# A change to a kernel

A Trainium2 kernel in Tile for eight cores. Each change is traced through the code before it is run; then its result is given, and at the end why.

## The inputs

From the reference program:

~~~python
kernel_name = 'mk_seq_postln_d1_jaxref_r4_49c945'
_drawn_inputs = setup_float32
def setup_float32(seed: int=0):
    np.random.seed(seed)
    _w = jnp.asarray
    def _L0_attn_setup():
        import jax, jax.numpy as jnp
        import numpy as np
        DIM_MODEL = 512
        DQK = 64
        DV = 64
        NUM_HEADS = 32
        NUM_GROUPS = 8
        H_PER_G = NUM_HEADS // NUM_GROUPS
        ROPE_THETA = 10000.0
        RMS_EPS = 1e-06
        def _rope(x):
            d = x.shape[-1]
            s = x.shape[-2]
            inv_freq = 1.0 / ROPE_THETA ** (jnp.arange(0, d, 2, dtype=jnp.float32) / d)
            ang = jnp.arange(s, dtype=jnp.float32)[:, None] * inv_freq[None, :]
            cos, sin = (jnp.cos(ang), jnp.sin(ang))
            x1, x2 = (x[..., :d // 2], x[..., d // 2:])
            return jnp.concatenate([x1 * cos - x2 * sin, x2 * cos + x1 * sin], axis=-1)
        key = jax.random.key(0)
        k1, k2, k3 = jax.random.split(key, 3)
        b, s = (2, 512)
        concat = NUM_HEADS * DQK + NUM_GROUPS * (DQK + DV)
        x = jax.random.normal(k1, (b, s, DIM_MODEL), dtype=jnp.float32)
        w_in = jax.random.normal(k2, (concat, DIM_MODEL), dtype=jnp.float32) * DIM_MODEL ** (-0.5)
        w_out = jax.random.normal(k3, (DIM_MODEL, NUM_HEADS * DV), dtype=jnp.float32) * (NUM_HEADS * DV) ** (-0.5)
        rms_w = jnp.ones((DIM_MODEL,), dtype=jnp.float32)
        return {'x': x, 'w_in': w_in, 'w_out': w_out, 'rms_w': rms_w}
    _L0_attn_in = _L0_attn_setup()
    def _L0_ffn_setup():
        import jax, jax.numpy as jnp
        import numpy as np
        def ternary_quantize(t, threshold, scale):
            return jnp.where(t > threshold, scale, jnp.where(t < -threshold, -scale, 0.0)).astype(t.dtype)
        key = jax.random.key(0)
        k1, k2, k3 = jax.random.split(key, 3)
        B, S, D = (4, 1024, 512)
        x = jax.random.normal(k1, (B, S, D), dtype=jnp.float32)
        weight = jax.random.normal(k2, (D, D), dtype=jnp.float32) * 0.02
        rram_variation = jax.random.normal(k3, (D, D), dtype=jnp.float32) * 0.05
        return {'x': x, 'weight': weight, 'rram_variation': rram_variation}
    _L0_ffn_in = _L0_ffn_setup()
    _d = {'L0_attn_x': _L0_attn_in['x'], 'L0_attn_w_in': _L0_attn_in['w_in'], 'L0_attn_w_out': _L0_attn_in['w_out'], 'L0_attn_rms_w': _L0_attn_in['rms_w'], 'L0_ffn_weight': _L0_ffn_in['weight'], 'L0_ffn_rram_variation': _L0_ffn_in['rram_variation']}
    _x0 = _d['L0_attn_x']
    _d['L0_attn_x'] = jax.random.normal(jax.random.fold_in(jax.random.key(0), 1), (2, 1024, 512), dtype=_x0.dtype)
    del _x0
    return _d
def setup_float32(seed=0):
    import zlib
    import numpy as np
    out = dict(_drawn_inputs(seed))
    spreads = {'L0_attn_rms_w': (1.0, 0.2)}
    factors = {}
    for name, (base, spread) in spreads.items():
        noise = np.random.default_rng([zlib.crc32(name.encode()), seed]).standard_normal(out[name].shape)
        drawn = base * np.exp(spread * noise) if base else spread * noise
        out[name] = jnp.asarray(drawn.astype(out[name].dtype))
    for name, factor in factors.items():
        out[name] = (out[name] * factor).astype(out[name].dtype)
    return out
def setup_inputs():
    return {k: jnp.asarray(v).astype(jnp.bfloat16) for k, v in setup_float32(0).items()}
~~~

## The kernel

This version passes the check below. Lines that stand in the diff are not repeated here, as marked.

~~~python
import numpy as np
import ml_dtypes
# ... lines 3 to 8 stand in the diff
BF = mybir.dt.bfloat16
F32 = mybir.dt.float32
bf16 = ml_dtypes.bfloat16
def input_shard_spec():
    return {
        "L0_attn_x": ("core_a", None, None),
        "L0_attn_w_out": (None, ("core_b", "hbm")),
    }
def _peer(arm, r):
    lg = arm.logical - arm.logical % 8 + r
    ph = logical_to_physical_core_id(lg, arm.node_id_4, trn_type="TRN2")
    pa = PhysicalAddress.from_phys(ph, node_id=arm.node_id_4)
    return pa, get_dma_mask_from_physical(int(arm) % 128, ph)
def _pick(mask, lo, n):
    e = [k for k in range(16) if mask >> k & 1]
    return sum(1 << k for k in e[lo:lo + n])
def _tables():
    d, s = 64, 1024
    inv = 1.0 / 10000.0 ** (np.arange(0, d, 2, dtype=np.float32) / d)
    ang = np.arange(s, dtype=np.float32)[:, None] * inv[None, :].astype(np.float32)
    cos, sin = np.cos(ang).T, np.sin(ang).T
    c = np.concatenate([cos] * 4, 0)
    sn = np.concatenate([-sin, sin, -sin, sin], 0)
    ident = np.eye(128, dtype=np.float32)
    rot = np.zeros((128, 128), np.float32)
# ... lines 34 to 40 stand in the diff
    x, w_in, w_out = ins["L0_attn_x"], ins["L0_attn_w_in"], ins["L0_attn_w_out"]
    rms_w, fw, fv = ins["L0_attn_rms_w"], ins["L0_ffn_weight"], ins["L0_ffn_rram_variation"]
    out = outs[0]
    tcos, tsin, tmat, tpair = _tables()
    dcos = nc.inline_tensor(tcos, name="tcos")
    dsin = nc.inline_tensor(tsin, name="tsin")
    dmat = nc.inline_tensor(tmat, name="tmat")
    dpair = nc.inline_tensor(tpair, name="tpair")
    def mm(o, l, r, start, stop):
        nc.tensor.matmul(o, lhsT=l, rhs=r, start=start, stop=stop, skip_group_check=True)
    with (
        tc.tile_pool(name="const", bufs=1) as cp,
        tc.tile_pool(name="work", bufs=2) as wp,
        tc.tile_pool(name="psS", bufs=2, space=bass.MemoryType.PSUM) as psS,
        tc.tile_pool(name="psO", bufs=2, space=bass.MemoryType.PSUM) as psO,
        tc.tile_pool(name="psM", bufs=2, space=bass.MemoryType.PSUM) as psM,
        tc.manual_schedule(engines={ET.PE, ET.Activation, ET.SP, ET.Pool, ET.DVE}),
    ):
        xT = cp.tile([128, 4, 1024], BF, name="xT")
        wraw = cp.tile([128, 4, 768], BF, name="wraw")
        rw = cp.tile([128, 4], BF, name="rw")
        mats = cp.tile([128, 512], BF, name="mats")
        ident, rotm, ident2, half = (mats[:, i * 128:(i + 1) * 128] for i in range(4))
        cosT = cp.tile([128, 1024], BF, name="cosT")
        sinT = cp.tile([128, 1024], BF, name="sinT")
        x0 = cp.tile([128, 2, 512], BF, name="x0")
        nc.scalar.dma_start(out=mats[:], in_=dmat[:, :])
        nc.scalar.dma_start(out=x0[:], in_=x[0, 0:256, :].rearrange("(j p) m -> p j m", p=128))
        sq4 = nc.sync.partition_id() % 4
        nc.sync.dma_start_transpose(out=wraw[:, :, 512:640], in_=w_in[bass.ds(sq4 * 128 + 2048, 128), :])
        nc.sync.dma_start_transpose(out=wraw[:, :, 0:512], in_=w_in[bass.ds(sq4 * 512, 512), :])
        nc.sync.dma_start_transpose(out=wraw[:, :, 640:768], in_=w_in[bass.ds(sq4 * 128 + 2560, 128), :])
        nc.scalar.dma_start(out=rw[:], in_=rms_w[:].rearrange("(k p) -> p k", p=128))
        nc.scalar.dma_start(out=cosT[:, 0:256], in_=dcos[:, 0:256])
        nc.scalar.dma_start(out=sinT[:, 0:256], in_=dsin[:, 0:256])
        nc.scalar.preload_act_table_set("natural_log_exp_and_others")
        for b in range(1, 4):
            nc.sync.dma_start_transpose(out=xT[:, :, b * 256:(b + 1) * 256], in_=x[0, b * 256:(b + 1) * 256, :])
        nc.sync.dma_start(out=cosT[:, 256:1024], in_=dcos[:, 256:1024])
        nc.sync.dma_start(out=sinT[:, 256:1024], in_=dsin[:, 256:1024])
        woT = cp.tile([128, 4, 512], BF, name="woT")
        fT = cp.tile([128, 4, 512], BF, name="fT")
        vT = cp.tile([128, 4, 512], BF, name="vT")
# ... lines 84 to 99 stand in the diff
        nc.vector.memset(eps5[:], 1e-5)
        ln33 = cp.tile([128, 1], F32, name="ln33")
        nc.vector.memset(ln33[:], float(np.log(0.33)))
        ones = cp.tile([128, 128], BF, name="ones")
        nc.vector.memset(ones[:], 1.0)
        zeros = cp.tile([128, 512], BF, name="zeros")
# ... lines 106 to 113 stand in the diff
        oT = cp.tile([128, 4, 1024], BF, name="oT")
        wfT = cp.tile([128, 4, 512], BF, name="wfT")
        rb, cs, s4s, qss, qrs = {}, {}, {}, {}, {}
        def clear(e):
            nc.gpsimd.memset(g[e][:], 0.0)
        def scale_w(f):
            if f in (0, 5):
                o, i = wT[:, f], wraw[:, :, 512 + 128 * (f // 5):640 + 128 * (f // 5)]
                (nc.gpsimd if f == 5 else nc.vector).tensor_tensor(
                    out=o, in0=i, in1=rw[:].unsqueeze(2).to_broadcast([128, 4, 128]), op=OP.mult)
            else:
                (nc.gpsimd if f == 4 else nc.vector).tensor_tensor(out=wT[:, f].rearrange("p k (g d) -> p k g d", g=2),
                                        in0=wraw[:, :, 0:512].rearrange("p k (g h d) -> p h k g d", g=2, h=4)[:, f - 1],
                                        in1=rw[:].unsqueeze(2).unsqueeze(3).to_broadcast([128, 4, 2, 64]), op=OP.mult)
        def prep0(b):
            bs = slice(b * 256, (b + 1) * 256)
            sq = wp.tile([128, 4, 256], BF, name="sq")
            if b == 0:
                pt = psM.tile([128, 4, 256], BF, name="ptx", tag="M")
                for j in range(2):
                    for k in range(4):
                        nc.tensor.transpose(pt[:, k, j * 128:(j + 1) * 128], x0[:, j, k * 128:(k + 1) * 128], ident)
                nc.vector.tensor_copy(out=xT[:, :, bs], in_=pt[:])
                nc.scalar.activation(out=sq[:], in_=pt[:], func=AF.Square)
                s4s[b] = sq
                return
            nc.scalar.activation(out=sq[:], in_=xT[:, :, bs], func=AF.Square)
            s2 = wp.tile([128, 2, 256], BF, name="s2")
            nc.vector.tensor_tensor(out=s2[:], in0=sq[:, 0:2, :], in1=sq[:, 2:4, :], op=OP.add)
            s4 = wp.tile([128, 1, 256], BF, name="s4")
            nc.vector.tensor_tensor(out=s4[:], in0=s2[:, 0:1, :], in1=s2[:, 1:2, :], op=OP.add)
            s4s[b] = s4
        def prep1(b):
            bs = slice(b * 256, (b + 1) * 256)
            s4 = s4s.pop(b)
            nk = s4.shape[1]
            ps = psM.tile([128, 258], F32, name="pss", tag="M")
            for k in range(nk):
                mm(ps[:, 0:256], ones[:], s4[:, k, :], k == 0, k == nk - 1)
            for j in range(2):
                for k in range(nk):
                    mm(ps[:, 256 + j:257 + j], s4[:, k, j * 128:(j + 1) * 128], ones[:, 0:1], k == 0, k == nk - 1)
            lr = wp.tile([128, 258], F32, name="lr")
            nc.scalar.activation(out=lr[:], in_=ps[:], func=AF.Ln, scale=1.0 / 512, bias=eps6[:])
            r = cp.tile([128, 258], F32, name=f"rb{b}")
            nc.scalar.activation(out=r[:], in_=lr[:], func=AF.Exp, scale=-0.5)
            c = cp.tile([128, 2, 256], BF, name=f"cs{b}")
            eng = nc.gpsimd if b else nc.vector
            eng.tensor_tensor(out=c[:, 0, :], in0=cosT[:, bs], in1=r[:, 0:256], op=OP.mult)
            eng.tensor_tensor(out=c[:, 1, :], in0=sinT[:, bs], in1=r[:, 0:256], op=OP.mult)
            rb[b], cs[b] = r, c
        early = {}
        def proj(b, f0, n, part=None):
            bs = slice(b * 256, (b + 1) * 256)
            ps = early.pop(b, None)
            done = int(ps is not None)
            if not done:
                ps = psM.tile([128, 512], F32, name="ps", tag="M")
            for j in range(done, part or n):
                for k in range(4):
                    mm(ps[:, j * 256:(j + 1) * 256], wT[:, f0 + j, k, :], xT[:, k, bs], k == 0, k == 3)
            if part:
                early[b] = ps
                return
            if n == 1:
                for j in range(2):
                    for k in range(4):
                        mm(ps[:, 256 + j * 128:384 + j * 128], xT[:, k, b * 256 + j * 128:b * 256 + (j + 1) * 128],
                           wT[:, 5, k, :], k == 0, k == 3)
            if b not in qss:
                qss[b] = wp.tile([128, 5, 256], BF, name="qs")
            nc.scalar.copy(out=qss[b][:, f0:f0 + n, :], in_=ps[:, 0:n * 256].rearrange("p (j t) -> p j t", j=n))
            if n == 1:
                for j in range(2):
                    nc.vector.tensor_scalar(out=v1[:, 2 * b + j, :, 0:64],
                                            in0=ps[:, 256 + j * 128:384 + j * 128].rearrange("p (g d) -> p g d", g=2),
                                            scalar1=rb[b][:, 256 + j:257 + j], scalar2=None, op0=OP.mult)
        def rotate(b):
            qrs[b] = wp.tile([128, 5, 256], BF, name="qr")
            for i in range(4):
                nc.sync.dma_start(out=qrs[b][32 * i:32 * i + 32], in_=qss[b][32 * (i ^ 1):32 * (i ^ 1) + 32])
        def rope(b, f0, n):
            bs = slice(b * 256, (b + 1) * 256)
            qs = qss[b][:, f0:f0 + n, :]
            if b in qrs:
                pr = qrs[b][:, f0:f0 + n, :]
            else:
                pt = psM.tile([128, 512], F32, name="pr", tag="M")
                mm(pt[:, 0:n * 256], rotm, qs.rearrange("p j t -> p (j t)"), True, True)
                pr = pt[:, 0:n * 256].rearrange("p (j t) -> p j t", j=n)
            c = cs[b]
            cb = c[:, 0, :].unsqueeze(1).to_broadcast([128, n, 256])
            sb = c[:, 1, :].unsqueeze(1).to_broadcast([128, n, 256])
            t1 = wp.tile([128, 5, 256], BF, name="t1")
            nc.vector.tensor_tensor(out=t1[:, 0:n], in0=qs, in1=cb, op=OP.mult)
            t2 = wp.tile([128, 5, 256], BF, name="t2")
            nc.vector.tensor_tensor(out=t2[:, 0:n], in0=pr, in1=sb, op=OP.mult)
            nc.vector.tensor_tensor(out=qk[:, f0:f0 + n, bs], in0=t1[:, 0:n], in1=t2[:, 0:n], op=OP.add)
        fu = {}
        def ffn_weights(i):
            a, step = divmod(i, 5)
            f, o = fT[:, a, :], wfT[:, a, :]
            if step == 0:
                fu[a] = [wp.tile([128, 512], BF, name=n) for n in ("ft", "fu")]
            t, u = fu[a]
            if step == 0:
                nc.vector.tensor_scalar(out=t[:], in0=f, scalar1=0.2, scalar2=None, op0=OP.is_gt)
            elif step == 1:
                nc.vector.tensor_scalar(out=u[:], in0=f, scalar1=-0.2, scalar2=None, op0=OP.is_lt)
            elif step == 2:
                nc.vector.tensor_tensor(out=u[:], in0=u[:], in1=t[:], op=OP.subtract)
            elif step == 3:
                nc.vector.tensor_scalar(out=t[:], in0=vT[:, a, :], scalar1=-1 / 0.6, scalar2=None, op0=OP.mult)
            else:
                nc.vector.tensor_tensor(out=o, in0=u[:], in1=t[:], op=OP.add)
        chunks = ((0, 2), (2, 2), (4, 2), (6, 1), (7, 1))
        its = []
        for c, (b0, nb) in enumerate(chunks):
            for h in range(4):
                if nb == 2:
                    its += [(c, h, (b0, b0 + 1), i == 0, i == c) for i, b0 in enumerate([2 * c] + list(range(0, 2 * c, 2)))]
                else:
                    n0 = b0 - 4
                    its += [(c, h, (b0,) + tuple(range(n0)), True, False), (c, h, tuple(range(n0, b0)), False, True)]
        P, po = {}, {}
        rls = cp.tile([128, 8, 4, 2], F32, name="rls")
        def qk_it(n):
            c, h, kbs, diag, last = its[n]
            b0, nb = chunks[c]
            s = psS.tile([128, 2, 512], F32, name="s", tag="S")
            m = 0
            for j, kb in enumerate(kbs):
                q0 = 128 if kb == b0 + 1 else 0
                w = nb * 128 - q0
                for gg in range(2):
                    sl = slice(64 * gg, 64 * gg + 64)
                    mm(s[:, gg, m:m + w], qk[sl, 0, kb * 128:(kb + 1) * 128],
                       qk[sl, 1 + h, b0 * 128 + q0:(b0 + nb) * 128], True, True)
                m += w
            p = wp.tile([128, 2, 512], BF, name="p", bufs=5)
            nc.scalar.activation(out=p[:, :, 0:m], in_=s[:, :, 0:m], func=AF.Exp, scale=0.125)
            if diag:
                if nb == 2:
                    pd = p[:].rearrange("p g (s q) -> p g s q", s=2)[:, :, :, 0:128]
                    pat = [[0, 2], [0, 2], [1, 128]]
                else:
                    pd, pat = p[:, :, 0:128], [[0, 2], [1, 128]]
                nc.gpsimd.affine_select(out=pd, in_=pd, pattern=pat, base=0,
                                        channel_multiplier=-1, compare_op=OP.is_ge, fill=0.0)
            P[n] = p
        def pv_it(n):
            c, h, kbs, diag, last = its[n]
            b0, nb = chunks[c]
            if diag:
                po[c, h] = psO.tile([128, 2, 2, 65], F32, name="po")
            p = P.pop(n)
            first = diag
            m = 0
            for kb in kbs:
                skip = kb == b0 + 1
                for gg in range(2):
                    for qb in range(skip, nb):
                        col = m + (qb - skip) * 128
                        mm(po[c, h][:, gg, qb, :], p[:, gg, col:col + 128], v1[:, kb, gg, :], first, last)
                        first = False
                m += (nb - skip) * 128
            if last:
                o = po.pop((c, h))
                rl = rls[:, b0:b0 + nb, h, :].rearrange("p q (g o) -> p g q o", o=1)
                nc.vector.reciprocal(out=rl, in_=o[:, :, 0:nb, 64:65])
# ... lines 284 to 291 stand in the diff
            ok = wp.tile([128, 32], F32, name="ok")[:, 0:8 * (b - a)]
            nc.vector.tensor_scalar(out=ok, in0=v, scalar1=SAFE, scalar2=None, op0=OP.is_le)
            nc.vector.scalar_tensor_tensor(out=ok, in0=v, scalar=1 / SAFE, in1=ok, op0=OP.is_ge, op1=OP.mult)
            safe = wp.tile([128, 1], BF, name="safe")
# ... lines 296 to 302 stand in the diff
            ta, tb = parts[i]
            rv = nc.values_load(cnt[0:1, i:i + 1], min_val=0, max_val=128)
            with tc.If(rv < 128, preferred_fallthrough_block=False):
                mask = wraw[:].rearrange("p a b -> p (a b)")[:, 0:1920]
                nc.vector.memset(mask, 0.0)
                nc.gpsimd.affine_select(out=mask, in_=mask, pattern=[[-1, 1920]], base=896, channel_multiplier=1,
                                        compare_op=OP.is_ge, fill=-3e38)
                kz = xT[:, 0:2, :]
                nc.vector.memset(kz, 0.0)
                for gg in range(2):
                    sl = slice(64 * gg, 64 * gg + 64)
                    nc.vector.tensor_copy(out=kz[sl, gg, :], in_=qk[sl, 0, :])
                with tc.For_i(ta, tb, 1) as t:
                    with tc.For_i(0, 4, 1) as h:
                        for gg in range(2):
                            s = psS.tile([128, 1024], F32, name="s", tag="S")
                            for k0 in (0, 512):
                                mm(s[:, k0:k0 + 512], qk[:, bass.ds(h + 1, 1), bass.ds(t * 128, 128)], kz[:, gg, k0:k0 + 512], True, True)
                            sc = wp.tile([128, 1024], F32, name="sc", bufs=1)
                            nc.vector.tensor_tensor(out=sc[:], in0=s[:], in1=mask[:, bass.ds(896 - t * 128, 1024)], op=OP.add)
                            mx = wp.tile([128, 1], F32, name="mx")
                            nc.vector.reduce_max(out=mx[:], in_=sc[:], axis=mybir.AxisListType.X)
                            nc.vector.tensor_scalar(out=mx[:], in0=mx[:], scalar1=-0.125, scalar2=None, op0=OP.mult)
                            pr = wp.tile([128, 1024], BF, name="ps_", bufs=1)
                            l = wp.tile([128, 1], F32, name="l")
                            nc.scalar.activation(out=pr[:], in_=sc[:], func=AF.Exp, scale=0.125, bias=mx[:], accum_out=l[:])
                            pt = psM.tile([128, 8, 128], BF, name="ptl", tag="M")
                            for k in range(8):
                                nc.tensor.transpose(pt[:, k, :], pr[:, k * 128:(k + 1) * 128], ident)
                            pT = wp.tile([128, 8, 128], BF, name="pT", bufs=1)
                            nc.vector.tensor_copy(out=pT[:], in_=pt[:])
                            o = psM.tile([128, 64], F32, name="o", tag="M")
                            for k in range(8):
                                mm(o[:], pT[:, k, :], v1[:, k, gg, 0:64], k == 0, k == 7)
                            nc.vector.reciprocal(out=l[:], in_=l[:])
                            nc.vector.tensor_scalar(out=ob[:, bass.ds(t, 1), bass.ds(h * 64 + gg * 256, 64)], in0=o[:].unsqueeze(1),
                                                    scalar1=l[:], scalar2=None, op0=OP.mult)
                for k in range(4):
                    with tc.For_i(ta, tb, 1) as t:
                        pt = psM.tile([128, 128], BF, name="ptt", tag="M")
                        nc.tensor.transpose(pt[:], ob[:, bass.ds(t, 1), k * 128:(k + 1) * 128], ident)
                        nc.vector.tensor_copy(out=oT[:, k, bass.ds(t * 128, 128)], in_=pt[:])
                with tc.For_i(ta, tb, 1) as t:
                    ps = psM.tile([128, 512], F32, name="pw", tag="M")
                    for k in range(4):
                        mm(ps[:], oT[:, k, bass.ds(t * 128, 128)], woT[:, k, :], k == 0, k == 3)
                    nc.vector.tensor_copy(out=snd[i][:, bass.ds(t - ta, 1), :], in_=ps[:].unsqueeze(1))
        def turn(c, hp, pool=psM, tag="M"):
            b0, nb = chunks[c]
            pt = pool.tile([128, 2, 256], BF, name="pt", tag=tag)
            for gg in range(2):
                for qb in range(nb):
                    o = gg * 256 + hp * 128
# ... lines 356 to 376 stand in the diff
            nv = wp.tile([128, 1], F32, name="nv")
            nc.vector.scalar_tensor_tensor(out=nv[:], in0=m2[:, 0:1], scalar=m2[:, 0:1], in1=m2[:, 1:2],
                                           op0=OP.mult, op1=OP.subtract)
            nc.scalar.activation(out=lv[:], in_=nv[:], func=AF.Ln, scale=-1.0, bias=eps5[:])
            res.extend([m2[:, 0:1], lv])
# ... lines 382 to 388 stand in the diff
                f, arg = t[0], t[1:]
                if f == "q":
                    qk_it(int(arg))
                elif f == "p":
                    pv_it(int(arg))
                elif f in "ABC":
                    proj(int(arg), 2 * "ABC".index(f), 2 if f != "C" else 1)
                elif f in "abc":
                    rope(int(arg), 2 * "abc".index(f), 2 if f != "c" else 1)
                elif f == "R":
                    rotate(int(arg))
                elif f == "r":
                    rope(int(arg), 0, 5)
                elif f == "W":
                    pw = psM.tile([128, 512], F32, name="pw", tag="M")
                    for _ in range(int(arg)):
                        mm(pw[:], ones[:], zeros[:], True, True)
                elif f == "Z":
                    clear(int(arg))
                elif f == "H":
                    with tc.high_priority(offset=int(arg.split(":")[0])):
                        run(arg.split(":")[1].replace(",", " "))
                elif f == "k":
                    proj(int(arg), 0, 2, 1)
                elif t == "L":
                    load_res()
                elif f == "w":
                    scale_w(int(arg))
                elif f == "s":
                    prep0(int(arg))
                elif f == "S":
                    prep1(int(arg))
                elif f == "f":
                    ffn_weights(int(arg))
# ... lines 423 to 436 stand in the diff
                for k in ks:
                    for i, ps in enumerate(go[e, t]):
# ... lines 439 to 445 stand in the diff
                    (nc.scalar.copy if eng[i] == "a" else nc.vector.tensor_copy)(out=snd[e][:, t, i * w:(i + 1) * w], in_=p_[:, 0:w])
            def send(e):
                for arm in tc.SwitchCoreId([ET.Pool]):
                    me = arm.logical % 8
                    tr = []
                    def put(s, d, pa, mask):
# ... lines 452 to 564 stand in the diff
                    go[f"m{e}{t}"] = lambda e=e, t=t: part0(e, t)
# ... lines 566 to 575 stand in the diff
~~~

## The check

Each version is built for the chip and then run in the instruction-level simulator with its race detector on. The run must end, and the outputs must be finite and agree with the reference within bounds. A version can fail by a data race, a semaphore race, a deadlock, NaN or inf, wrong values, a read of memory that it has not written, or a refusal by the build. The simulator fills memory that was never written with NaN and refuses most reads of bytes that still belong to an earlier tile. Tile gives a tile its slot at its first write; tiles of one tag take their slots in the order in which the code first writes them, while other ready work may be reordered; a deadlock over slots is found when the kernel is built.

## Change 1, to the kernel above

~~~diff
--- before.py
+++ after.py
@@ -3,6 +3,9 @@
 from concourse import mybir, bass
 from concourse.libnrt import (PhysicalAddress, get_dma_mask_from_physical, logical_to_physical_core_id)
 ET = mybir.EngineType
+T0 = (0, 512, 768, 896)
+NT = (4, 2, 1, 1)
+NS = (1, 2, 4, 4)
 SAFE = 1e18
 AF = mybir.ActivationFunctionType
 OP = mybir.AluOpType
@@ -34,7 +37,7 @@
     for m in range(128):
         rot[m ^ 32, m] = 1.0
     half = (np.arange(128)[:, None] // 64 == np.arange(128)[None, :] // 64).astype(np.float32)
-    pair = 0.25 * (np.arange(128)[:, None] % 32 == np.arange(128)[None, :] % 32)
+    pair = np.concatenate([(np.arange(128)[:, None] % r == np.arange(128)[None, :] % r) * (r / 128) for r in (64, 32)], 1)
     return c.astype(bf16), sn.astype(bf16), np.concatenate([ident, rot, 2 * ident, half], 1).astype(bf16), pair.astype(np.float32)
 def kernel(tc, ins, outs):
     nc = tc.nc
@@ -84,16 +87,16 @@
         nc.sync.dma_start_transpose(out=woT[:], in_=w_out[:, :])
         nc.sync.dma_start_transpose(out=fT[:], in_=fw[:, :])
         nc.sync.dma_start_transpose(out=vT[:], in_=fv[:, :])
-        pair = cp.tile([128, 128], F32, name="pair")
-        xres = [cp.tile([128, 128 if e == 2 else 512], BF, name=f"xres{e}") for e in range(3)]
+        pair = cp.tile([128, 256], F32, name="pair")
+        xres = [cp.tile([128, 512 // NS[e]], BF, name=f"xres{e}") for e in range(4)]
         def load_res():
             nc.sync.dma_start(out=pair[:], in_=dpair[:, :])
             nc.sync.dma_start(out=xres[0][:], in_=x[0, bass.ds(sq4 * 128, 128), :])
-            for t in range(3):
-                nc.sync.dma_start(out=xres[1][32 * t:32 * t + 32, :], in_=x[0, bass.ds(sq4 * 32 + 512 + 128 * t, 32), :])
-            for o in range(4):
-                nc.sync.dma_start(out=xres[2][32 * o:32 * o + 32, :],
-                                  in_=x[0, bass.ds(sq4 * 32 + 896, 32), o * 128:(o + 1) * 128])
+            for e in range(1, 4):
+                n, w = 128 // NS[e], 512 // NS[e]
+                for o in range(NS[e]):
+                    nc.sync.dma_start(out=xres[e][n * o:n * o + n, :],
+                                      in_=x[0, bass.ds(sq4 * n + T0[e], n), o * w:(o + 1) * w])
         eps6 = cp.tile([128, 1], F32, name="eps6")
         nc.vector.memset(eps6[:], 1e-6)
         eps5 = cp.tile([128, 1], F32, name="eps5")
@@ -106,8 +109,8 @@
         nc.vector.memset(zeros[:], 0.0)
         v1 = cp.tile([128, 8, 2, 65], BF, name="v1")
         nc.vector.memset(v1[:, :, :, 64:65], 1.0)
-        rcv = [cp.tile([128, 4, 128 if e == 2 else 512], BF, name=f"rcv{e}") for e in range(3)]
-        g = [cp.tile([128, (8, 6, 2)[e], 512], BF, name=f"g{e}") for e in range(3)]
+        rcv = [cp.tile([128, 4, 512 // NS[e]], BF, name=f"rcv{e}") for e in range(4)]
+        g = [cp.tile([128, 2 * NT[e], 512], BF, name=f"g{e}") for e in range(4)]
         wT = cp.tile([128, 6, 4, 128], BF, name="wT")
         qk = cp.tile([128, 5, 1024], BF, name="qk")
         ob = cp.tile([128, 8, 512], BF, name="ob")
@@ -284,8 +287,8 @@
                 nc.vector.tensor_tensor(
                     out=ob[:, b0:b0 + nb, :].rearrange("p q (g h d) -> p g q h d", g=2, h=4)[:, :, :, h, :],
                     in0=o[:, :, 0:nb, 0:64], in1=rl.to_broadcast([128, 2, nb, 64]), op=OP.mult)
-        cnt = cp.tile([128, 3], mybir.dt.int32, name="cnt")
-        parts = ((0, 4), (4, 7), (7, 8))
+        cnt = cp.tile([128, 4], mybir.dt.int32, name="cnt")
+        parts = ((0, 4), (4, 6), (6, 7), (7, 8))
         def check(i):
             a, b = parts[i]
             v = rls[:, a:b].rearrange("p t h g -> p (t h g)")
@@ -296,7 +299,7 @@
             nc.vector.tensor_reduce(out=safe[:], in_=ok, axis=mybir.AxisListType.X, op=OP.min)
             go["safe"] = safe
         def vote(i):
-            n = (psS if i == 2 else psM).tile([128, 1], F32, name="n", tag="S" if i == 2 else "M")
+            n = (psS if i == 3 else psM).tile([128, 1], F32, name="n", tag="S" if i == 3 else "M")
             mm(n[:], ones[:], go["safe"][:], True, True)
             nc.vector.tensor_copy(out=cnt[:, i:i + 1], in_=n[:])
         def fence(i):
@@ -356,21 +359,23 @@
                     nc.tensor.transpose(pt[:, gg, qb * 128:(qb + 1) * 128], ob[:, b0 + qb, o:o + 128], ident)
             nc.vector.tensor_copy(out=oT[:].rearrange("p (g hp) t -> p hp g t", g=2)[:, hp, :, b0 * 128:(b0 + nb) * 128],
                                   in_=pt[:, :, 0:nb * 128])
-        def stats(z, n, split, res):
+        def stats(z, e, res):
             st = wp.tile([128, 6], F32, name="st")
-            nc.vector.bn_stats(out=st[:n], in_=z)
+            nc.vector.bn_stats(out=st[:], in_=z)
             mv = wp.tile([128, 2], F32, name="mv")
-            nc.vector.bn_aggr(out=mv[:n], in_=st[:n])
+            nc.vector.bn_aggr(out=mv[:], in_=st[:])
             lv = wp.tile([128, 1], F32, name="lv")
-            if not split:
-                yield
-                nc.scalar.activation(out=lv[:n], in_=mv[:n, 1:2], func=AF.Ln, bias=eps5[:n])
-                res.extend([mv[:n, 0:1], lv])
+            if NS[e] == 1:
+                yield
+                yield
+                nc.scalar.activation(out=lv[:], in_=mv[:, 1:2], func=AF.Ln, bias=eps5[:])
+                res.extend([mv[:, 0:1], lv])
                 return
             nc.vector.scalar_tensor_tensor(out=mv[:, 1:2], in0=mv[:, 0:1], scalar=mv[:, 0:1], in1=mv[:, 1:2],
                                            op0=OP.mult, op1=OP.add)
-            pm = psO.tile([128, 2], F32, name="pm", tag="po")
-            mm(pm[:], pair[:], mv[:], True, True)
+            yield
+            pm = (psO if e == 3 else psM).tile([128, 2], F32, name="pm", tag="po" if e == 3 else "M")
+            mm(pm[:], pair[:, 64 * NS[e] - 128:64 * NS[e]], mv[:], True, True)
             yield
             m2 = wp.tile([128, 2], F32, name="m2")
             nc.vector.tensor_copy(out=m2[:], in_=pm[:])
@@ -382,7 +387,7 @@
         with tc.tile_pool(name="keep", bufs=1) as kp:
           go = {}
           snd = {}
-          for i in range(3):
+          for i in range(4):
               go[f"K{i}"], go[f"V{i}"], go[f"F{i}"] = (lambda f=f, i=i: f(i) for f in (check, vote, fence))
           def run(tokens):
             for t in tokens.split():
@@ -423,14 +428,15 @@
                 elif f == "T":
                     turn(int(arg[0]), int(arg[1]))
                 else:
-                    go[t]()
-          run("Z0 W4 s0 w0 W3 k0 w1 w2 w4 w5 Z2 Z1 w3 S0 A0 B0 a0 s1 C0 S1 b0 A1 s2 c0 B1 q0 C1 R1 q1 s3 S2 A2 q2 q3 r1 p0 p1 B2 C2 R2 p2 p3 S3")
+                    for _ in range(int(t.split("*")[1]) if "*" in t else 1):
+                        go[t.split("*")[0]]()
+          run("Z0 W4 s0 w0 W3 k0 w1 w2 w4 w5 Z3 Z2 Z1 w3 S0 A0 B0 a0 s1 C0 S1 b0 A1 s2 c0 B1 q0 C1 R1 q1 s3 S2 A2 q2 q3 r1 p0 p1 B2 C2 R2 p2 p3 S3")
           run("q4 q5 A3 q6 q7 p4 p5 B3 q8 q9 r2 p6 p7 C3 R3 L q10 q11 p8 p9 T00 T01 q12 q13 p10 p11 r3")
           with tc.collective(replica_groups=[list(range(8))],
-                             shared_outs=[t[:] for t in rcv + g], sems=6) as cc:
+                             shared_outs=[t[:] for t in rcv + g], sems=8) as cc:
             def part0(e, t, ks=(0, 2, 1, 3)):
-                t0 = (0, 512, 896)[e] + t * 128
-                nh = 2 if e == 2 or (e, t) == (1, 2) else 1
+                t0 = T0[e] + t * 128
+                nh = 2 if e == 3 else 1
                 if (e, t) not in go:
                     go[e, t] = [psM.tile([128, 512], F32, name="pw", tag="M") for _ in range(nh)]
                 w = 512 // nh
@@ -439,7 +445,7 @@
                         mm(ps[:, 0:w], oT[:, k, t0:t0 + 128], woT[:, k, i * w:(i + 1) * w], k == 0, k == 3)
             def part1(e, t, eng):
                 if e not in snd:
-                    snd[e] = kp.tile([128, (4, 3, 1)[e], 512], BF, name=f"snd{e}")
+                    snd[e] = kp.tile([128, NT[e], 512], BF, name=f"snd{e}")
                 ps = go.pop((e, t))
                 w = 512 // len(ps)
                 for i, p_ in enumerate(ps):
@@ -452,113 +458,98 @@
                         tr.append(bass.RemoteDMATransfer(
                             srcs=[bass.Src(s)], dsts=[bass.Dst(d, rid=pa.rid, pnc=pa.pnc, write_sem=cc.sems[e].sem)],
                             dma_engine_mask=mask))
+                    n, w = 128 // NS[e], 512 // NS[e]
                     for i in range(4):
                         pa, m = _peer(arm, me - me % 4 + i)
-                        if e == 0:
-                            put(snd[e][:, i, :], rcv[e][:, me % 4, :], pa, _pick(m, 4 * i, 4))
-                        elif e == 1:
-                            for t in range(3):
-                                put(snd[e][32 * i:32 * i + 32, t, :], rcv[e][32 * t:32 * t + 32, me % 4, :], pa,
-                                    _pick(m, 4 * i + t, 1))
-                        else:
-                            for o in range(4):
-                                put(snd[e][32 * i:32 * i + 32, 0, o * 128:(o + 1) * 128], rcv[e][32 * o:32 * o + 32, me % 4, :],
-                                    pa, _pick(m, 4 * i + o, 1))
+                        r = n * i
+                        for o in range(NS[e]):
+                            put(snd[e][r % 128:r % 128 + n, r // 128, o * w:(o + 1) * w], rcv[e][n * o:n * o + n, me % 4, :],
+                                pa, _pick(m, 4 * i + 4 // NS[e] * o, 4 // NS[e]))
                     cc.remote_dma_fused(tr)
             def receive(e):
-                cc.wait_inc(cc.sems[e], (16, 12, 16)[e], acquire=[rcv[e][:]], expected_ns=3500)
+                cc.wait_inc(cc.sems[e], 16, acquire=[rcv[e][:]], expected_ns=3500)
             def tail(e):
-                split = e == 2
-                n = 96 if e == 1 else 128
-                w = 128 if split else 512
-                z = (psS if e else psM).tile([128, 512], F32, name="z", tag="S" if e else "M")[0:n, 0:w]
-                mm(z, ident2[0:n, 0:n], xres[e][0:n, :], True, False)
+                last = e == 3
+                ns = NS[e]
+                n, w = 128 // ns, 512 // ns
+                z = (psS if last else psM).tile([128, 512], F32, name="z", tag="S" if last else "M")[:, 0:w]
+                mm(z, ident2, xres[e][:], True, False)
                 for i in range(4):
-                    mm(z, ident[0:n, 0:n], rcv[e][0:n, i, :], False, i == 3)
-                if not split:
-                    zs = wp.tile([128, 512], F32, name="zs")[0:n, 0:w]
+                    mm(z, ident, rcv[e][:, i, :], False, i == 3)
+                if not last:
+                    zs = wp.tile([128, 512], F32, name="zs")[:, 0:w]
                     nc.scalar.copy(out=zs, in_=z)
                     z = zs
                 yield
                 res = []
-                yield from stats(z, n, split, res)
+                yield from stats(z, e, res)
                 mean, lv = res
                 sd = wp.tile([128, 1], F32, name="sd")
                 rs = wp.tile([128, 1], F32, name="rs")
-                nc.scalar.activation(out=sd[:n], in_=lv[:n], func=AF.Exp, scale=0.5, bias=ln33[:n])
-                nc.scalar.activation(out=rs[:n], in_=lv[:n], func=AF.Exp, scale=-0.5)
+                nc.scalar.activation(out=sd[:], in_=lv[:], func=AF.Exp, scale=0.5, bias=ln33[:])
+                nc.scalar.activation(out=rs[:], in_=lv[:], func=AF.Exp, scale=-0.5)
                 yield
                 lo = wp.tile([128, 1], F32, name="lo")
-                nc.vector.tensor_tensor(out=lo[:n], in0=mean, in1=sd[:n], op=OP.subtract)
-                a = wp.tile([128, 512], BF, name="a")[0:n, 0:w]
-                nc.vector.tensor_scalar(out=a, in0=z, scalar1=mean, scalar2=sd[:n], op0=OP.subtract, op1=OP.is_gt)
-                nq = wp.tile([128, 512], BF, name="nq")[0:n, 0:w]
-                nc.vector.scalar_tensor_tensor(out=nq, in0=z, scalar=lo[:n], in1=a, op0=OP.is_lt, op1=OP.subtract)
-                if not split:
-                    yield
+                nc.vector.tensor_tensor(out=lo[:], in0=mean, in1=sd[:], op=OP.subtract)
+                a = wp.tile([128, 512], BF, name="a")[:, 0:w]
+                nc.vector.tensor_scalar(out=a, in0=z, scalar1=mean, scalar2=sd[:], op0=OP.subtract, op1=OP.is_gt)
+                nq = wp.tile([128, 512], BF, name="nq")[:, 0:w]
+                nc.vector.scalar_tensor_tensor(out=nq, in0=z, scalar=lo[:], in1=a, op0=OP.is_lt, op1=OP.subtract)
+                yield
+                nb = w // 128
                 pt = psM.tile([128, 4, 128], BF, name="pt2", tag="M")
-                for k in range(w // 128):
-                    nc.tensor.transpose(pt[:, k, 0:n], nq[:, k * 128:(k + 1) * 128], ident[0:n, 0:n])
-                if split:
-                    yield
+                for k in range(nb):
+                    nc.tensor.transpose(pt[:, k, :], nq[:, k * 128:(k + 1) * 128], ident)
                 nqT = wp.tile([128, 4, 128], BF, name="nqT")
-                nc.vector.tensor_copy(out=nqT[:, 0:w // 128, 0:n], in_=pt[:, 0:w // 128, 0:n])
-                if not split:
-                    yield
-                x1 = wp.tile([128, 512], F32, name="x1")[0:n, 0:w]
-                nc.vector.tensor_scalar(out=x1, in0=z, scalar1=mean, scalar2=rs[:n], op0=OP.subtract, op1=OP.mult)
-                hp = (psS if split else psM).tile([128, 512], F32, name="hp", tag="S" if split else "M")[0:n, 0:w]
+                nc.vector.tensor_copy(out=nqT[:, 0:nb, :], in_=pt[:, 0:nb, :])
+                yield
+                x1 = wp.tile([128, 512], F32, name="x1")[:, 0:w]
+                nc.vector.tensor_scalar(out=x1, in0=z, scalar1=mean, scalar2=rs[:], op0=OP.subtract, op1=OP.mult)
+                hp = (psS if last else psM).tile([128, 512], F32, name="hp", tag="S" if last else "M")[:, 0:w]
                 for k in range(4):
-                    if split:
-                        for o in range(4):
-                            mm(hp[32 * o:32 * o + 32], nqT[:, 0, 32 * k:32 * k + 32], wfT[:, k, o * 128:(o + 1) * 128], k == 0, k == 3)
-                    else:
-                        mm(hp, nqT[:, k, 0:n], wfT[:, k, :], k == 0, k == 3)
-                yield
-                z2 = wp.tile([128, 512], F32, name="z2")[0:n, 0:w]
+                    for o in range(ns):
+                        mm(hp[n * o:n * o + n], nqT[:, k % nb, n * (k // nb):n * (k // nb) + n], wfT[:, k, o * w:(o + 1) * w],
+                           k == 0, k == 3)
+                yield
+                z2 = wp.tile([128, 512], F32, name="z2")[:, 0:w]
                 nc.vector.scalar_tensor_tensor(out=z2, in0=hp, scalar=0.3, in1=x1, op0=OP.mult, op1=OP.add)
                 res = []
-                if not split:
-                    yield
-                yield from stats(z2, n, split, res)
+                yield from stats(z2, e, res)
                 mean, lv = res
                 rs = wp.tile([128, 1], F32, name="rs2")
-                nc.scalar.activation(out=rs[:n], in_=lv[:n], func=AF.Exp, scale=-0.5)
+                nc.scalar.activation(out=rs[:], in_=lv[:], func=AF.Exp, scale=-0.5)
                 yield
                 o_ = kp.tile([128, w], BF, name=f"o{e}")
-                nc.vector.tensor_scalar(out=o_[0:n], in0=z2, scalar1=mean, scalar2=rs[:n], op0=OP.subtract, op1=OP.mult)
-                yield
-                n_g = (8, 6, 8)[e]
+                nc.vector.tensor_scalar(out=o_[:], in0=z2, scalar1=mean, scalar2=rs[:], op0=OP.subtract, op1=OP.mult)
+                yield
                 for arm in tc.SwitchCoreId([ET.Pool]):
                     me = arm.logical % 8
                     pa, m = _peer(arm, 0)
-                    q, b = me % 4, me // 4
                     tr = []
                     def put(s, d, lo_, n_):
                         tr.append(bass.RemoteDMATransfer(
-                            srcs=[bass.Src(s)], dsts=[bass.Dst(d, rid=pa.rid, pnc=pa.pnc, write_sem=cc.sems[3 + e].sem)],
+                            srcs=[bass.Src(s)], dsts=[bass.Dst(d, rid=pa.rid, pnc=pa.pnc, write_sem=cc.sems[4 + e].sem)],
                             dma_engine_mask=_pick(m, lo_, n_)))
-                    if e == 0:
-                        for o in range(2):
-                            put(o_[:, o * 256:(o + 1) * 256], g[e][:, me, o * 256:(o + 1) * 256], 4 * o, 4)
-                    elif e == 1:
-                        for t in range(3):
-                            put(o_[32 * t:32 * t + 32, :], g[e][32 * q:32 * q + 32, 3 * b + t, :], 2 * t, 2)
-                    else:
-                        for o in range(4):
-                            put(o_[32 * o:32 * o + 32, :], g[e][32 * q:32 * q + 32, b, o * 128:(o + 1) * 128], 2 * o, 2)
+                    r = n * (me % 4)
+                    slot = NT[e] * (me // 4) + r // 128
+                    np_ = max(2, ns)
+                    for i in range(np_):
+                        o, f = i * ns // np_, i * 512 // np_
+                        put(o_[n * o:n * o + n, f - o * w:f - o * w + 512 // np_],
+                            g[e][r % 128:r % 128 + n, slot, f:f + 512 // np_], 8 // np_ * i, 8 // np_)
                     cc.remote_dma_fused(tr)
                 yield
                 for arm in tc.SwitchCoreId([ET.Pool]):
                     if arm.logical % 8 == 0:
-                        cc.wait_inc(cc.sems[3 + e], 8 * n_g, acquire=[g[e][:]], expected_ns=3500)
-                r0, nt = ((0, 4), (512, 3), (896, 1))[e]
+                        cc.wait_inc(cc.sems[4 + e], 64, acquire=[g[e][:]], expected_ns=3500)
+                nt = NT[e]
                 for b in range(2):
-                    nc.sync.dma_start(out=out[b, r0:r0 + nt * 128, :].rearrange("(j p) m -> p j m", p=128),
+                    nc.sync.dma_start(out=out[b, T0[e]:T0[e] + nt * 128, :].rearrange("(j p) m -> p j m", p=128),
                                       in_=g[e][:, nt * b:nt * b + nt, :])
-            for e in range(3):
+                yield
+            for e in range(4):
                 it = tail(e)
-                go[f"t{e}"] = lambda it=it: next(it, None)
+                go[f"t{e}"] = lambda it=it: next(it)
                 go[f"X{e}"] = lambda e=e: send(e)
                 go[f"Y{e}"] = lambda e=e: receive(e)
                 for t in range(4):
@@ -566,10 +557,10 @@
                     go[f"e{e}{t}av"] = lambda e=e, t=t: part1(e, t, "av")
                     go[f"e{e}{t}a"] = lambda e=e, t=t: part1(e, t, "a")
                     go[f"e{e}{t}v"] = lambda e=e, t=t: part1(e, t, "v")
-            go["g2"] = lambda: part0(2, 0, (0, 2))
-            go["G2"] = lambda: part0(2, 0, (1, 3))
+            go["g3"] = lambda: part0(3, 0, (0, 2))
+            go["G3"] = lambda: part0(3, 0, (1, 3))
             go["U4"] = lambda: turn(4, 1, psS, "S")
-            run("K0 q14 q15 p12 p13 T10 T11 f0 f1 q16 q17 f2 f3 m00 e00a p14 p15 V0 f4 f5 f6 m01 e01v q18 q19 f7 m02 e02a p16 p17 f8 f9 m03 e03v q20 q21 F0 X0 p18 q22 f10 f11 p19 q23 f12 f13 "
-                "f14 f15 p20 p21 q24 q25 f16 f17 p22 p23 q26 q27 f18 f19 T20 T21 p24 p25 Y0 t0 t0 t0 m10 e10a q28 q29 t0 p26 p27 m11 e11a q30 q31 t0 p28 p29 t0 t0 "
-                "q32 q33 t0 t0 p30 p31 K1 q34 t0 T30 T31 V1 q35 t0 p32 m12 e12av F1 X1 p33 q36 q37 p34 p35 t0 q38 q39 T40 p36 p37 Y1 t1 p38 p39 g2 K2 U4 V2 t1 G2 e20av F2 X2 "
-                "t1 t1 t1 t1 Y2 t2 t1 t2 t1 t2 t1 t1 t1 t2 t2 t2 t2 t2 t1 " + "t2 " * 7)
+            run("K0 q14 q15 p12 p13 T10 T11 m00 e00a q16 q17 V0 m01 e01v p14 p15 q18 q19 m02 e02a p16 p17 m03 e03v F0 X0 f0 f1 q20 q21 f2 f3 p18 p19 f4 f5 f6 f7 q22 q23 f8 f9 f10 f11 "
+                "p20 p21 f12 f13 f14 q24 q25 f15 f16 f17 p22 p23 Y0 t0 T20 T21 f18 f19 q26 q27 t0*2 p24 p25 t0 m10 e10a K1 q28 q29 t0 V1 p26 p27 t0 m11 e11v q30 q31 F1 X1 t0 p28 p29 t0 "
+                "q32 q33 t0*2 p30 p31 K2 q34 T30 T31 t0 V2 q35 p32 t0 m20 e20v F2 X2 t0 p33 q36 q37 Y1 t1 t1*2 p34 p35 t1 q38 q39 t1 p36 T40 p37 t1 p38 t1 p39 t1 g3 U4 K3 V3 G3 e30av F3 X3 "
+                "Y2 t2 t1*2 t2 t1 t2 t1 t2*2 t2*2 Y3 t3 t2*2 t3*2 t1 t3*2 t2 t3*2 t2 t3*3 t2 t3*2 t2 t3")
~~~

### Trace

1. The diff, in order.
- `T0`, `NT`, `NS`: four parts, starts 0/512/768/896, 4/2/1/1 row blocks, 1/2/4/4 column splits.
- `pair`: two 128-column matrices, F32 [128,256].
- `xres`, `load_res`: four tiles, generic slices.
- `rcv`, `g`: four each. `cnt` has 4 columns, `parts` 4 ranges, and `vote(3)` takes tag "S".
- `stats`: keyed on `e`, all 128 partitions, two yields on either path; `pm` is in psM for e=1,2 and in psO for e=3.
- `run`: a `*` repeat count. Tokens `Z3 Z2 Z1`.
- `sems=8`; `part0`, `part1`, `send`, `receive`, `tail` made generic; a final yield; `next(it)` without default; a new token order.

2. Pair matrices. The slice is `pair[:, 64 * NS[e] - 128:64 * NS[e]]`. NS=2 gives 0:128, built with r=64 and weight 0.5; NS=4 gives 128:256, r=32 and weight 0.25. Partition 64*o+token averages two halves and 32*o+token four quarters, so each matches its layout. `load_res` fills all 256 columns from `dpair`.

3. Are all bytes of `xres` and `rcv` written? For e=1, n=64 and w=256: `xres[1]` gets partitions 0:64 from columns 0:256 and 64:128 from 256:512. e=2 and e=3 have four pieces of 32 by 128. `xres[0]` has its own DMA of 128 rows. In `send`, e=1, i=3: r=192, source `snd[1][64:128, 1, o*256:...]`, destination `rcv[1][64*o:64*o+64, me%4, :]`. For e=0, i=3: r=384, block 3, whole tile. For e=3, i=3: rows 96:128. Four senders fill the four middle indices, so each `rcv` is complete.

4. Does the count of 16 hold? Each sender uses NS transfers of `4 // NS[e]` engines, so four engines, and four senders make 16. In the old code a transfer's mask size was likewise its increment: three one-engine transfers from four senders were the 12. Highest engine index for NS=4, i=3, o=3 is 12+3=15; for NS=2 it is 12+2 with two engines, 14 and 15. In range.

5. The gather. `np_ = max(2, ns)`, each with `8 // np_` engines: eight per core, 64 in all, the value waited for. e=0, me=5: r=128, slot=4+1=5, halves 0:256 and 256:512. e=1, me=7: r=192, slot=2+1=3, partitions 64:128, `o`=0,1, source `o_[64*o:..., 0:256]`. e=3, me=6: r=64, slot 1, partitions 64:96, quarters. Output slices `nt * b:nt * b + nt` agree with these slots. All four `g` tiles are cleared by `Z0 Z3 Z2 Z1` before the collective, so cores without the wait also read defined bytes. Sems 4 to 7 fit `sems=8` and no sem is used for two parts.

6. Does `next(it)` run out or stop short? Yields in `tail`: after z 1, stats 2 and 3, after `rs` 4, after `nq` 5, after `nqT` 6, after `hp` 7, stats 8 and 9, after `rs2` 10, after `o_` 11, after the send 12, after the output DMA 13. Both stats branches give two. Tokens of t0: 1, 3, 4, 5, 6, 7, 8, 10, 11, 12, 13. Of t1: 1, 3, 4, 5, 6, 7, 8, then 10, 11, 12, 13. Of t2: 1, 2, 3, 5, 7, 9, 10, 11, 12, 13. Of t3: 1, 3, 5, 7, 10, 12, 13. Thirteen each: every output is written and no StopIteration arises.

7. Split FFN matmul. For e=1, `nb`=2; z partition 64*o+token, column c of half o is feature 256*o+c. Feature block k therefore lies in transposed block k%2, columns 64*(k//2), which is `nqT[:, k % nb, n * (k // nb):...]`. k=3: block 1, columns 64:128. Output `hp[64:128]` has M=64, N=256. Does one group's start clear the other's bits? The Trainium skill's PSUM page confines the clear to the bank and the quadrants written; halves use quadrants 0-1 and 2-3. For e=0, k%4 and n*0 give the old form. For ns=4 it is block 0, columns 32*k, as before.

8. Data before use in the token order. T10/T11 follow p11 and precede m00. T20/T21 follow p23; m10 and m11 read blocks 4,5. T30/T31 follow p31; m20 reads block 6. T40 follows p35, which finishes heads 0,1 of chunk 4; `g3` reads k=0,2, that is hp 0; U4 follows p39 and `G3` reads k=1,3. K0..K3 follow p11, p23, p31, p39, and no K falls between a K and its V. Each F comes after its V and the `e` tokens filling `snd`. f0..f19 all precede t0 step 7, the first reader of `wfT`.

9. Do PSUM slots close a cycle? "M" has two. Any `m`/`e` pair is adjacent; `g3` takes both "M" slots until `e30av`, with U4, K3, V3, G3 between, and U4 and V3 use "S". t1 then stands after step 8: `hp` read, `pm` not yet taken. Later t2 holds `pm` from step 9 to 10, while t3 steps 2 to 5 take no "M" tile; t3's `pt2` at step 6 comes after t2 step 10. t2's `hp` is written at step 7 and read at step 8 with only t3's z, in "S", between. t3 uses "S" for z and `hp`: two slots, no later user. Its `pm` takes "po" after every `po` was consumed by p39.

10. Do the two-slot work tiles deadlock with t1, t2, t3 interleaved? t0 ends before t1 starts. `m2` lives over steps 4 to 7 and 10 to 11. Order: t1 10, t1 11, t2 4-7, t3 4,5, t2 10, t3 6,7, t2 11, t3 10. At most two are live. `z2` lives 8 to 11: t1 11 precedes t2 8, t2 11 precedes t3 8. `mv` lives 2 to 3 and 8 to 9: t2 8,9 then t3 2,3. `zs` of t1 is finished at step 7, before t2 step 1. `rs2` of t2 ends before t3 step 10. `lv`, `nv` are consumed within a step. The `p` tiles, five slots, reach at most four live.

11. Cross-core waits. Each X precedes its Y in the same order on every core, and core 0's 64-count wait at step 13 needs only the step 12 of all eight cores, which depends on earlier sends: X2 precedes t0 step 13, Y3 precedes t1 step 13. No ring forms.

12. Operand legality and space. `hp` with `x1`, and z with `a`, put one tensor input in PSUM on VectorE. `bn_stats` gets at most 512 columns. `rcv` shrinks from 9 to 8 KiB per partition, `g` and `snd` stay level, `pair` grows 512 bytes; the total does not grow.

13. Weighing. No fault was found. The riskiest new access is the read of `m2` as `mean` for three interleaved tails over two slots, closed by the order `t3*2 t2 t3*2 t2 t3*3`, which keeps two alive; the two-slot `g3` hold is closed by `vote(3)` and U4 in psS. Remaining doubt is unseen builder behaviour around four fences and eight semaphores. The forecast is that it passes.

Verdict before the run: it passes the check (chance of passing: 88 in 100).

### Result

The version passed the check.

## Why change 1 passed

A near version deadlocked:

~~~text
concourse.bass_interp.DeadlockException: Deadlock detected!
Tile pw_4129 (needed by I-4131, InstMatmult from kernel.py::53) is waiting for a slot of tag 'M' of pool 'psM' (bufs=2); all of that tag's slots are held by hp_4109, pw_4128.
If the tiles on a line above must be live at the same time, raise bufs= for their tag or give some of them another tag.
Core 0, ins I-4132, InstMatmult from kernel.py::53 deadlocked waiting for instruction I-4131, InstMatmult from kernel.py::53 to start in instruction I-4132
Core 0, ins I-4133, InstMatmult from kernel.py::53 deadlocked waiting for instruction I-4132, InstMatmult from kernel.py::53 to start in instruction I-4133
[cut]
~~~

From that version to this one:

~~~diff
--- before.py
+++ after.py
@@ -563,4 +563,4 @@
             run("K0 q14 q15 p12 p13 T10 T11 m00 e00a q16 q17 V0 m01 e01v p14 p15 q18 q19 m02 e02a p16 p17 m03 e03v F0 X0 f0 f1 q20 q21 f2 f3 p18 p19 f4 f5 f6 f7 q22 q23 f8 f9 f10 f11 "
                 "p20 p21 f12 f13 f14 q24 q25 f15 f16 f17 p22 p23 Y0 t0 T20 T21 f18 f19 q26 q27 t0*2 p24 p25 t0 m10 e10a K1 q28 q29 t0 V1 p26 p27 t0 m11 e11v q30 q31 F1 X1 t0 p28 p29 t0 "
-                "q32 q33 t0*2 p30 p31 K2 q34 T30 T31 t0 V2 q35 p32 t0 m20 e20v F2 X2 t0 p33 q36 q37 Y1 t1 t1*2 p34 p35 t1 q38 q39 t1 p36 T40 p37 t1 p38 t1 p39 g3 U4 K3 V3 G3 e30av F3 X3 "
-                "t1 Y2 t2 t1*2 t2 t1 t2 t1 t2*2 t2*2 Y3 t3 t2*2 t3*2 t1 t3*2 t2 t3*2 t2 t3*3 t2 t3*2 t2 t3")
+                "q32 q33 t0*2 p30 p31 K2 q34 T30 T31 t0 V2 q35 p32 t0 m20 e20v F2 X2 t0 p33 q36 q37 Y1 t1 t1*2 p34 p35 t1 q38 q39 t1 p36 T40 p37 t1 p38 t1 p39 t1 g3 U4 K3 V3 G3 e30av F3 X3 "
+                "Y2 t2 t1*2 t2 t1 t2 t1 t2*2 t2*2 Y3 t3 t2*2 t3*2 t1 t3*2 t2 t3*2 t2 t3*3 t2 t3*2 t2 t3")
~~~

`g3` is the tightest place. `part0(3, 0, (0, 2))` has `nh = 2`, so it first writes two tiles `pw` of tag "M" in `psM`, whose pool has `bufs=2`. Both stay held until `e30av` copies them out, so no other "M" tile may be live at that point.

The near version ran `t1` seven times before `g3`. The seventh call writes `hp`; the eighth reads it in `nc.vector.scalar_tensor_tensor(out=z2, in0=hp, ...)`. That eighth call stood at the head of the last string, `t1 Y2 t2`, behind `e30av F3 X3`. The message shows exactly this: the second `pw_4129` waits while `hp_4109` and `pw_4128` hold the slots. The cycle closes on VectorE: `ET.DVE` is among the engines of `tc.manual_schedule`, the `hp` read is written behind the second copy of `e30av`, and that copy needs `pw_4129`.

The passing version takes that `t1` away from before `Y2` and keeps thirteen calls in all, so the eighth stands ahead of `g3`. There `hp` is read, and the generator pauses at the yield before `pm`, the next "M" tile. Until `e30av`, `U4` and `V3` use "S".

The rule, a tile keeps its slot until its last reader, and a tag has `bufs` slots, comes from the message and the code. The near version was stopped at build, so no program reached a chip.

The trace in hindsight. Step 9 decided it: "t1 then stands after step 8: `hp` read, `pm` not yet taken" is the exact state that the near version lacked when `g3` asked for both slots. Step 6 supplies the count of thirteen yields that step 9 rests on.

Step 13 ranks `m2` first and credits the `g3` hold to "`vote(3)` and U4 in psS" alone; the placement of the eighth `t1`, stated in step 9, is equally needed.

Step 4 infers from the old totals that a transfer adds one count per engine in its mask; no printed line states that rule. The pass settles, for the build, the doubt over four fences and eight semaphores.

To carry over. When a hand-ordered schedule interleaves generator tails with a step that takes every slot of a PSUM tag, list which tiles of that tag still have a reader later in the order at that step. One such reader behind the step's own release on the same engine, where `tc.manual_schedule` fixes that engine's order, is a build-time deadlock.
